# A change to a kernel

A Trainium2 kernel in Tile. Each change is traced through the code before it is run; then its result is given, and at the end why.

## The inputs

From the reference program:

~~~python
kernel_name = 'mk_conv_attn_hybrid_d2_conv_nchw128_f0ea8f'
~~~

The reference program's inputs, by name, type and shape:

~~~text
x: float32 [4, 128, 64, 64]
L0_conv_w_off: float32 [18, 128, 3, 3]
L0_conv_b_off: float32 [18]
L0_conv_w_mask: float32 [9, 128, 3, 3]
L0_conv_b_mask: float32 [9]
L0_conv_weight: float32 [128, 128, 3, 3]
L0_conv_bias: float32 [128]
L1_attn_rx_theta: float32 [8]
L1_attn_ry_theta: float32 [8]
L1_attn_w_comb: float32 [128, 128]
L1_attn_b_comb: float32 [128]
L1_attn_w1: float32 [512, 8]
L1_attn_b1: float32 [512]
L1_attn_w2: float32 [128, 512]
L1_attn_b2: float32 [128]
L1_attn_g1: float32 [128]
L1_attn_beta1: float32 [128]
L1_attn_g2: float32 [128]
L1_attn_beta2: float32 [128]
L1_ffn_router_w: float32 [128, 8]
L1_ffn_router_b: float32 [8]
L1_ffn_expert_w: float32 [8, 128, 128]
L1_ffn_expert_b: float32 [8, 128]
~~~

## The kernel

This version passes the check below. Parts that the changes do not touch are left out, as marked.

~~~python
import math
from contextlib import ExitStack
import concourse.bass as bass
import concourse.tile as tile
from concourse import mybir
from concourse.masks import make_identity
from concourse._compat import with_exitstack
F32 = mybir.dt.float32
I32 = mybir.dt.int32
F32R = mybir.dt.float32r
AF = mybir.ActivationFunctionType
ALU = mybir.AluOpType
AX = mybir.AxisListType
PE = mybir.EngineType.PE
DVE = mybir.EngineType.DVE
SP = mybir.EngineType.SP
POOL = mybir.EngineType.Pool
PSUM = bass.MemoryType.PSUM
DRAM = bass.MemoryType.DRAM
P = 128
C = 128
HH = 64
WW = 64
NPOS = HH * WW
NBLK = NPOS // P
CH = 512
NCH = NPOS // CH
KK = 9
HEADS = 16
HD = 8
NGRP = 4
FFN = 512
NE = 8
TW = WW + 3
LO = -2.0
HI = HH + 0.5
ROUND = 12582912.0
LAG = 2
LOTS = ([range(8)], [range(8)], [range(4), range(4, 8)], [[c] for c in range(8)])
NP2 = 7
NV = 3
NF2 = 11
NST = 3
NET = 2
NQV = 4
NCU = 2
QW = HD + 1
QG = 4 * QW
QL = QG
QR = HEADS * QW
PI2_A = 6.28125
PI2_B = 2.0 * math.pi - PI2_A
SIN = (-0.1666666596354223, 0.00833324210801853, -0.00019822735835019672, 2.6347445557912756e-06)
class Beside:
    STEP = 1.82
    RATE = 0.44
    LATE = 0.50
    def __init__(self):
        self.now = self.credit = self.dve = self.pool = self.bank = 0.0
        self.lock = None
        self.rate = self.RATE
        self.fills = 1
        self.queue = []
        self.deferred = []
    def later(self, when, emit):
        self.deferred.append((when, emit))
    def flush(self, until=None):
        while self.deferred:
            due = min(self.deferred, key=lambda d: d[0])
            if until is not None and due[0] > until:
                return
            self.deferred.remove(due)
            due[1]()
    def add(self, name, gen, rank, first=False):
        job = dict(name=name, gen=gen, rank=rank, late=not first, ready=self.now, need=None)
        if self._next(job):
            self.queue.append(job)
            self._sort()
    def _sort(self):
        self.queue.sort(key=lambda j: (j["rank"], j["late"]))
    def _next(self, job):
        job["need"] = next(job["gen"], None)
        return job["need"] is not None
    def _run(self, job):
        pe, dve, lat, hold, _ = job["need"]
# ... lines 86 to 100 left out
    def _fits(self, job, backlog):
        pe, dve, lat, hold, after = job["need"]
        if max(job["ready"], after) > self.now + 0.3:
            return False
        if (dve or not pe) and self.dve - self.now > backlog:
            return False
        return not pe or hold is None or not (
            self.lock not in (None, job) or (self.lock is None and self.bank > self.now + 0.4)
        )
# ... lines 110 to 124 left out
    def rank(self, name, rank):
        for j in self.queue:
            if j["name"] == name:
                j["rank"] = rank
        self._sort()
    def has(self, name):
        return any(j["name"] == name for j in self.queue)
    def force(self, name):
        def begin(job):
            pe, dve, lat, hold, after = job["need"]
            return max(self.now, job["ready"], after, self.dve - 2.0, self.bank if pe else 0.0)
# ... lines 136 to 145 left out
    def gathered(self):
        self.pool = max(self.pool, self.now + 0.3) + 3.9
        return self.pool + 2.8
    def powered(self):
        self.pool = max(self.pool, self.dve + 0.2) + 1.1
        self.floor = self.pool + 0.3
    def drain(self, name=None):
        while True:
            self.flush()
            left = [j for j in self.queue if name is None or j["name"] == name]
            if not left:
                return
            job = left[0] if left[0]["need"][3] is None else self.lock or left[0]
            self._run(job)
FREE = -1.0
def need(pe=0.0, dve=0.0, lat=0.0, hold=False, after=0.0):
    return pe, dve, lat, hold, after
def ve(n, ops=1):
    return ops * (0.17 + n / 960.0)
MM256 = 0.44
MM128 = 0.23
def tr(n):
    return 0.13 + 0.115 * n
# ... lines 169 to 191 left out
):
    nc = tc.nc
    NB = x.shape[0]
    xf = x.rearrange("b c h w -> b c (h w)")
    of = out.rearrange("b c h w -> b c (h w)")
    cpool = ctx.enter_context(tc.tile_pool(name="const", bufs=1))
    big = ctx.enter_context(tc.tile_pool(name="big", bufs=1))
    work = ctx.enter_context(tc.tile_pool(name="work", bufs=2))
    dram = ctx.enter_context(tc.tile_pool(name="table", bufs=1, space=DRAM))
    ps_s = ctx.enter_context(tc.tile_pool(name="ps_s", bufs=3, space=PSUM))
    ps_a = ctx.enter_context(tc.tile_pool(name="ps_a", bufs=1, space=PSUM))
    ps_m = ctx.enter_context(tc.tile_pool(name="ps_m", bufs=1, space=PSUM))
# ... lines 204 to 209 left out
    def misc(name):
        if alone:
            return ps_s.tile([P, 2, 512], F32, tag="sc", name=name)[:, 0, :]
        return ps_m.tile([P, 512], F32, tag="misc", name=name)
    def by_columns(dst, lhsT, rhs, start, stop):
        for c in range(0, P, 32):
            nc.tensor.matmul(
                dst[c : c + 32], lhsT=lhsT[:, c : c + 32], rhs=rhs, start=start, stop=stop
            )
    ident = cpool.tile([P, P], F32, name="ident")
    make_identity(nc, ident)
    expo = cpool.tile([P, 4], F32, name="expo")
    nc.vector.memset(expo, -0.5)
    not_yet = []
    def fill(t, ap, late):
        def emit():
            nc.scalar.dma_start(out=t, in_=ap)
        if late:
            not_yet.append(emit)
        else:
            emit()
    def load(ap, shape, name, late=False):
        t = cpool.tile(shape, F32, name=name)
        fill(t, ap, late)
        return t
    def load_bc(ap, n, name, late=False):
        t = cpool.tile([P, n], F32, name=name)
        fill(t, ap.to_broadcast([P, n]), late)
        return t
    gm = load(gmean, [P, P], "gm")
    NTAB = 2
    tabs = [dram.tile([TW * TW + 1, 2 * C], F32, name=f"tab{i}") for i in range(NTAB)]
    def borders(tab, queue):
        zero = work.tile([P, 4, 4, P], F32, tag="st", name="zero", bufs=NST)
        zero = zero.rearrange("p r h x -> p r (h x)")[:TW, :2, : 2 * C]
        nc.gpsimd.memset(zero, 0.0)
        tv = tab[: TW * TW].rearrange("(y x) c -> y x c", x=TW)
        queue.dma_start(out=tab[TW * TW :], in_=zero[:1, 0])
        for s in (0, TW - 2):
            queue.dma_start(out=tv[s : s + 2].rearrange("y x c -> x y c"), in_=zero)
            queue.dma_start(out=tv[2 : TW - 2, s : s + 2, :], in_=zero[: TW - 4])
    borders(tabs[0], nc.scalar)
    wom_sb = cpool.tile([P, KK, 32], F32, name="wom_sb")
    nc.vector.memset(wom_sb, 0.0)
    nc.scalar.dma_start(out=wom_sb[:, :, :27], in_=wom)
    bom_sb = cpool.tile([P, 1], F32, name="bom_sb")
# ... lines 256 to 266 left out
    vec_sb = cpool.tile([P, 6, C], F32, name="vec_sb")
# ... lines 268 to 270 left out
    rw_sb = cpool.tile([P, 32], F32, name="rw_sb")
# ... lines 272 to 276 left out
    w1_4 = work.tile([32, FFN], F32, tag="f2", name="w1_4", bufs=NF2)
    for i in range(4):
        fill(w1_4[HD * i : HD * (i + 1), :], w1, True)
    is_lo = cpool.tile([32, 1], F32, name="is_lo")
    is_hi = cpool.tile([32, 1], F32, name="is_hi")
    pick = ident[:32, :32].rearrange("p (r l d) -> p l r d", l=2, d=HD)
    w1_h = work.tile([32, FFN], F32R, tag="f2", name="w1_h", bufs=NF2)
    w1_x = cpool.tile([32, FFN], F32R, name="w1_x")
    down = cpool.tile([P, NE], F32, name="down")
# ... lines 286 to 290 left out
        yield need(dve=2 * cost)
        for part in (PI2_A, PI2_B):
            nc.vector.scalar_tensor_tensor(a, n, -part, a, ALU.mult, ALU.add)
        yield need(dve=3 * cost)
        nc.vector.tensor_scalar(n, a, -1.0, -math.pi / 2.0, ALU.mult, ALU.add)
        nc.vector.scalar_tensor_tensor(a, a, -math.pi / 2.0, n, ALU.add, ALU.max)
        yield need(dve=2 * cost)
        nc.vector.tensor_tensor(n, a, a, ALU.mult)
        nc.vector.tensor_scalar(r, n, -SIN[-1], None, ALU.mult)
        yield need(dve=(len(SIN) - 1) * cost)
        for c in SIN[-2::-1]:
            nc.vector.scalar_tensor_tensor(r, r, -c, n, ALU.add, ALU.mult)
        yield need(dve=cost)
        nc.vector.scalar_tensor_tensor(dst, r, -1.0, a, ALU.add, ALU.mult)
    def rsqrt(dst, var, eps, n, tag):
        t = work.tile([P, n], F32, tag=tag, name=tag)
        nc.vector.tensor_scalar(t, var, eps, None, ALU.add)
        beside.later(
            beside.dve, lambda: nc.gpsimd.tensor_tensor(dst, t, expo[:, :n], ALU.pow)
        )
        beside.powered()
    cry = cpool.tile([P, HD], F32, name="cry")
    cry_n = cpool.tile([P, HD], F32, name="cry_n")
    cry_r = cpool.tile([P, HD], F32, name="cry_r")
    def settle():
        nc.vector.tensor_reduce(is_hi, pick[:, 0], AX.XY, ALU.add)
        nc.vector.tensor_reduce(is_lo, pick[:, 1], AX.XY, ALU.add)
        nc.vector.tensor_copy(w1_h, w1_4)
        nc.vector.tensor_tensor(w1_4, w1_4, w1_h.bitcast(F32), ALU.subtract)
        nc.vector.tensor_scalar(w1_h, w1_h.bitcast(F32), is_hi, None, ALU.mult)
        nc.vector.scalar_tensor_tensor(w1_x, w1_4, is_lo, w1_h.bitcast(F32), ALU.mult, ALU.add)
        for _ in cosine(cry, ry_sb, cry_n, cry_r, 0.0):
            pass
    NFX = 1
    fxs = []
    for i in range(NFX):
        t = big.tile([P, 4, QR], F32, name=f"fx{i}")
        nc.gpsimd.memset(t, 0.0)
        h = t[:, :, : HEADS * QW].rearrange("p j (h d) -> p j h d", d=QW)
        nc.gpsimd.memset(h[:, :, :, HD : HD + 1], 1.0)
        fxs.append((t, h))
    def parked(shape, name, n=2):
        return [
            [dram.tile(shape, F32, name=f"{name}{i}_{c}") for c in range(NCH)] for i in range(n)
        ]
# ... lines 336 to 342 left out
    partd = [[dram.tile([P, CH], F32, name=f"part{g}_{c}") for c in range(NCH)] for g in range(NGRP)]
    smd = [dram.tile([32, KK, 4, 4, P], F32, name=f"smd{i}") for i in range(2)]
    etd = {}
    def group_norm(b, xc, got):
        st = work.tile([P, 8, 6], F32, tag="gn_st", name=f"gn_st{b}")
# ... lines 348 to 350 left out
        yield need(dve=0.3, lat=0.3)
        mv = work.tile([P, 2], F32, tag="gn_mv", name=f"gn_mv{b}")
        nc.vector.bn_aggr(mv, st)
        yield need(pe=0.31, dve=0.4, lat=0.3)
        pm = misc(f"gn_pm{b}")
        nc.tensor.matmul(pm[:, 0:1], lhsT=gm, rhs=mv[:, 0:1], start=True, stop=True)
        mg = work.tile([P, 1], F32, tag="gn_mg", name=f"gn_mg{b}")
        nc.vector.tensor_copy(mg, pm[:, 0:1])
        d = work.tile([P, 1], F32, tag="gn_d", name=f"gn_d{b}")
        nc.vector.tensor_tensor(d, mv[:, 0:1], mg, ALU.subtract)
        nc.vector.scalar_tensor_tensor(d, d, d, mv[:, 1:2], ALU.mult, ALU.add)
        yield need(pe=0.31, dve=0.2, lat=0.2)
        pv = misc(f"gn_pv{b}")
        nc.tensor.matmul(pv[:, 0:1], lhsT=gm, rhs=d, start=True, stop=True)
        rs = work.tile([P, 1], F32, tag="gn_rs", name=f"gn_rs{b}")
        rsqrt(rs, pv[:, 0:1], 1e-5, 1, "gn_t")
        got.extend((mg, rs))
    def spare(name):
        t = work.tile([P, 4, 4, P], F32, tag="et", name=name, bufs=NET)
        return t.rearrange("p r h x -> p (r h x)")
    def corner_table(b, xc, mg, rs, tab):
        tv = tab[: TW * TW].rearrange("(y x) (k c) -> y x k c", x=TW, c=C)
        for ch in range(NBLK // 8):
            yield need(dve=ve(1024), lat=0.3)
            part = xc[:, 1024 * ch : 1024 * (ch + 1)]
            nc.vector.tensor_scalar(part, part, mg, rs, ALU.subtract, ALU.mult)
            if b == 0 and ch == 3:
                tok = spare(f"tok{b}_{ch}").rearrange("p (i c) -> p i c", c=C)[:, :8]
            else:
                tok = work.tile([P, 3, 4 * C], F32, tag="v", name=f"tok{b}_{ch}", bufs=NV)
                tok = tok.rearrange("p k (q c) -> p (k q) c", c=C)[:, :8]
            for i in range(0, 8, 4):
                yield need(pe=tr(4), dve=ve(512), lat=FREE)
                pt = misc(f"tok_ps{b}_{ch}_{i}")
                for n in range(4):
                    j = 8 * ch + i + n
                    nc.tensor.transpose(
                        pt[:, C * n : C * (n + 1)], xc[:, P * j : P * (j + 1)], ident
                    )
                nc.vector.tensor_copy(
                    tok[:, i : i + 4, :], pt.rearrange("p (i c) -> p i c", c=C)
                )
            def put(ch=ch, tok=tok):
                for par in range(2):
                    for k in range(2):
                        y0 = 16 * ch + par + 2 - k
                        queue = nc.scalar if b == 0 and par == 1 and ch < 3 else nc.sync
                        queue.dma_start(
                            out=tv[y0 : y0 + 15 : 2, 2 : 2 + WW, k].rearrange("y x c -> x y c"),
                            in_=tok[WW * par : WW * (par + 1)],
                        )
            beside.later(beside.dve, put)
    def offsets(b, xn, idx, wt, rest):
        xn3 = xn.rearrange("p (h w) -> p h w", w=WW)
        HB = NBLK // 2
        def temp(name, n, half):
            return work.tile([P, HB, n], F32, tag="p2", name=f"{name}{b}_{half}", bufs=NP2)
        def products(half, got):
            for n, k in enumerate((4, 0, 1, 2, 3, 5, 6, 7, 8)):
                for top in range(0, 8, 4):
                    last = n == KK - 1 and top == 4
                    yield need(pe=MM256, dve=ve(512) if last else 0.0, lat=0.2 if last else FREE, hold=not last)
                    if n == 0 and top == 0:
                        po = misc(f"om_ps{b}_{half}")
                        p3 = po.rearrange("p (h w) -> p h w", w=WW)
                    dy, dx = k // 3 - 1, k % 3 - 1
                    for c in range(4):
                        r0 = 32 * half + 8 * c
                        ra, rb_ = max(r0 + top, -dy), min(r0 + top + 4, HH - dy)
                        ca, cb = max(0, -dx), min(WW, WW - dx)
                        nc.tensor.matmul(
                            p3[32 * c : 32 * (c + 1), ra - r0 : rb_ - r0, ca:cb],
                            lhsT=wom_sb[:, k, :],
                            rhs=xn3[:, ra + dy : rb_ + dy, ca + dx : cb + dx],
                            start=(n == 0 and top == 0), stop=last,
                        )
            oc = work.tile([P, 512], F32, tag="p2", name=f"oc{b}_{half}", bufs=NP2)
            nc.vector.tensor_scalar(oc, po, bom_sb, None, ALU.add)
            yield need(pe=tr(4), dve=ve(432), lat=0.2)
            om = temp("om", 27, half)
            got.append(om)
            pt = misc(f"oc_ps{b}_{half}")
            for i in range(4):
                nc.tensor.transpose(
                    pt[:, P * i : P * (i + 1)], oc[:, P * i : P * (i + 1)], ident
                )
            nc.vector.tensor_copy(
                om.rearrange("p (c i) k -> p i c k", i=4),
                pt.rearrange("p (i c k) -> p i c k", c=4, k=32)[:, :, :, :27],
            )
        def rows_and_weights(half, om):
            blk = slice(HB * half, HB * (half + 1))
            yield need(dve=ve(288, 2))
            mk = temp("mk", KK, half)
            nc.scalar.activation(mk, om[:, :, 18:27], AF.Exp, scale=-1.0)
            p = om[:, :, 0:18]
            nc.vector.tensor_tensor(p, p, grid_sb[:, blk, :], ALU.add)
            nc.vector.tensor_scalar(p, p, LO, HI, ALU.max, ALU.min)
            yield need(dve=ve(288, 3))
            fl, up, ix = temp("fl", 18, half), temp("up", 18, half), temp("ix", KK, half)
            nc.vector.tensor_scalar(fl, p, ROUND, None, ALU.add)
            nc.vector.tensor_scalar(fl, fl, ROUND, None, ALU.subtract)
            nc.vector.tensor_tensor(up, fl, p, ALU.is_gt)
            yield need(dve=ve(288, 2))
            nc.vector.tensor_tensor(fl, fl, up, ALU.subtract)
            nc.vector.tensor_tensor(p, p, fl, ALU.subtract)
            yield need(dve=ve(144, 3) + 0.6)
            def of_axis(t, a):
                return t.rearrange("p j (k a) -> p j k a", a=2)[:, :, :, a]
            nc.vector.tensor_scalar(mk, mk, 1.0, None, ALU.add)
            nc.vector.reciprocal(mk, mk)
            nc.vector.tensor_scalar(
                ix, of_axis(fl, 0), float(TW), 2.0 * TW + 2.0, ALU.mult, ALU.add
            )
            nc.vector.tensor_tensor(idx[:, blk, :], ix, of_axis(fl, 1), ALU.add)
            yield need(dve=ve(288))
            nc.vector.tensor_scalar(up, p, -1.0, 1.0, ALU.mult, ALU.add)
            for dy in range(2):
                yield need(dve=ve(144, 3), lat=0.2)
                nc.vector.tensor_tensor(ix, of_axis(p if dy else up, 0), mk, ALU.mult)
                for dx in range(2):
                    nc.vector.tensor_tensor(
                        wt[:, blk, :, 2 * dx + dy], ix, of_axis(p if dx else up, 1), ALU.mult
                    )
        got = []
        yield from products(0, got)
        yield from rows_and_weights(0, got[0])
        yield from products(1, got)
        rest.append(rows_and_weights(1, got[1]))
    def deform(b, tab, idx, wt, rest):
        units = [
            (ch, kg, j) for ch in range(NCH) for kg in range(3) for j in range(4 * ch, 4 * ch + 4)
        ]
        ahead = []
        issued = 0
        def early(n):
            return b == 0 and n < 3 * 12
        def gather(last):
            nonlocal issued
            while issued < len(units) and issued <= last + (4 if early(issued) else 2):
                n = issued
                issued += 1
                _, kg, j = units[n]
                if early(n) and n % 5 > 2:
                    v = spare(f"v{b}_{j}_{kg}")[:, : 12 * C].rearrange("p (k q) -> p k q", k=3)
                else:
                    v = work.tile([P, 3, 4 * C], F32, tag="v", name=f"v{b}_{j}_{kg}", bufs=NV)
                for k in range(3):
                    kk = 3 * kg + k
                    nc.gpsimd.indirect_dma_start(
                        out=v[:, k, :], out_offset=None, in_=tab,
                        in_offset=bass.IndirectOffsetOnAxis(ap=idx[:, j, kk : kk + 1], axis=0),
                    )
                ahead.append((v, beside.gathered()))
        sent = 0.0
        moved = []
        gather(-1)
        for n, (ch, kg, j) in enumerate(units):
            progress[b] = 0.1 + 0.9 * n / len(units)
            if b == 0 and n == 36:
                yield need(dve=5.0)
                settle()
            while not ahead:
                yield need(lat=0.5)
            v, landed = ahead.pop(0)
            v4 = v.rearrange("p k (q c) -> p (k q) c", c=C)
            w12 = wt[:, j, 3 * kg : 3 * kg + 3, :].rearrange("p k q -> p (k q)")
            yield need(dve=ve(1536), after=landed)
            nc.vector.tensor_tensor(v4, v4, w12[:, :, None].to_broadcast([P, 12, C]), ALU.mult)
            if moved:
                yield need(pe=0.01, dve=ve(384))
                moved.pop()()
            yield need(dve=ve(768) + ve(384))
            nc.vector.tensor_tensor(v[:, :, : 2 * C], v[:, :, : 2 * C], v[:, :, 2 * C :], ALU.add)
            nc.vector.tensor_tensor(v[:, :, :C], v[:, :, :C], v[:, :, C : 2 * C], ALU.add)
            if b == 0 and ch < 2:
                if n % 12 == 0:
                    while len(summed) < ch:
                        yield need(lat=0.5)
                    sT = big.tile([P, KK, CH], F32, tag="xs", name=f"sT_first{ch}")
                yield need(pe=tr(3), lat=FREE, hold=True)
                pt = misc(f"sT_ps{j}_{kg}")
                for k in range(3):
                    nc.tensor.transpose(pt[:, P * k : P * (k + 1)], v[:, k, :C], ident)
                def move(sT=sT, kg=kg, i=j % 4, pt=pt):
                    nc.vector.tensor_copy(
                        sT[:, 3 * kg : 3 * kg + 3, P * i : P * (i + 1)],
                        pt[:, : 3 * P].rearrange("p (k c) -> p k c", c=P),
                    )
                moved.append(move)
                beside.later(beside.now + 0.8, lambda n=n: gather(n))
                if n % 12 == 11:
                    yield need(pe=0.01, dve=ve(384))
                    moved.pop()()
                    featuring.append(True)
                    beside.add("prepare", convolved(b, ch, sT), 0.5, True)
                    if ch == 0:
                        yield from rest
                continue
            yield need(dve=ve(384))
            if j % 4 == 0:
                beside.flush(sent)
                tr9 = work.tile([P, 4, 4, 4, 32], F32, tag="st", name=f"tr{b}_{ch}_{kg}", bufs=NST)
            for k in range(3):
                nc.vector.transpose(
                    out=tr9[:, k, :, j % 4, :],
                    in_=v[:, k, :C].rearrange("p (c i) -> p c i", i=32),
                )
            beside.later(beside.dve, lambda n=n: gather(n))
            if j % 4 < 3:
                continue
            while kg == 0 and len(featuring) > 1:
                yield need(lat=1.0)
            def put(ch=ch, kg=kg, tr9=tr9):
                for o in range(4):
                    nc.sync.dma_start(
                        out=smd[ch % 2][:, 3 * kg : 3 * kg + 3, :, o].rearrange(
                            "i k c n -> i (k c) n"
                        ),
                        in_=tr9[32 * o : 32 * (o + 1), :3].rearrange("p k c j t -> p (k c) (j t)"),
                    )
            sent = beside.dve
            beside.later(sent, put)
            if kg == 2:
                while len(summed) < ch if b == 0 else featuring:
                    yield need(lat=1.0)
                featuring.append(True)
                beside.later(
                    beside.dve + 0.1,
                    lambda ch=ch: beside.add("prepare", convolved(b, ch), 0.5, True),
                )
        while featuring:
            yield need(lat=1.0)
    def convolved(b, ch, sT=None):
        xr = work.tile([P, CH], F32, tag="p2", name=f"xr{b}_{ch}", bufs=NP2)
        nc.sync.dma_start(out=xr, in_=xf[b, :, CH * ch : CH * (ch + 1)])
        in_order = sT is not None
        if not in_order:
            yield need(lat=2.5)
            sT = big.tile([P, KK, CH], F32, tag="xs", name=f"sT{b}_{ch}")
        def get(kg):
            for c in range(4):
                nc.sync.dma_start(
                    out=sT[32 * c : 32 * (c + 1), 3 * kg : 3 * kg + 3],
                    in_=smd[ch % 2][:, 3 * kg : 3 * kg + 3, c].rearrange("i k o n -> i k (o n)"),
                )
        if not in_order:
            get(0)
            yield need(lat=6.0)
            get(1)
            yield need(lat=4.0)
        for k in range(KK):
            if k == 2 and not in_order:
                get(2)
            for hf in range(2):
                last = k == KK - 1 and hf == 1
                yield need(pe=MM256, dve=ve(128, 4) if last else 0.0, lat=0.2 if last else FREE, hold=not last)
                if k == 0 and hf == 0:
                    po = misc(f"conv_ps{b}_{ch}")
                by_columns(
                    po[:, 256 * hf : 256 * (hf + 1)], wconv_sb[:, k, :],
                    sT[:, k, 256 * hf : 256 * (hf + 1)], k == 0 and hf == 0, last,
                )
        summed.append(True)
        for o in range(4):
            of_block = xr.rearrange("p (j o t) -> p j o t", o=4, t=32)[:, :, o]
            if in_order:
                of_block = xr[:, P * o : P * (o + 1)].rearrange("p (j t) -> p j t", t=32)
            nc.vector.scalar_tensor_tensor(
                of_block, po[:, P * o : P * (o + 1)].rearrange("p (j t) -> p j t", t=32), bconv_sb,
                of_block, ALU.add, ALU.add,
            )
        yield need(pe=tr(4), dve=ve(512))
        pt = misc(f"x2_ps{b}_{ch}")
        for k in range(4):
            nc.tensor.transpose(pt[:, P * k : P * (k + 1)], xr[:, P * k : P * (k + 1)], ident)
        x2 = work.tile([P, 4, C], F32, tag="p2", name=f"x2_{b}_{ch}", bufs=NP2)
        nc.vector.tensor_copy(x2, pt.rearrange("p (i c) -> p i c", c=C))
        beside.later(beside.dve, lambda: nc.sync.dma_start(out=x2d[b][ch], in_=x2))
        mean = work.tile([P, 4], F32, tag="lt_m", name=f"mean{b}_{ch}")
        rstd = work.tile([P, 4], F32, tag="lt_r", name=f"rstd{b}_{ch}")
        yield from features(b, ch, x2, mean, rstd)
    def layer_norm_stats(src, mean, rstd, tag):
        mv = work.tile([P, 4, 2], F32, tag=f"{tag}_mv", name=f"{tag}_mv")
        for i in range(4):
            if i % 2 == 0:
                yield need(dve=2 * (ve(128) + 0.15))
            st = work.tile([P, 6], F32, tag=f"{tag}_st", name=f"{tag}_st", bufs=4)
            nc.vector.bn_stats(st, src[:, i, :])
            nc.vector.bn_aggr(mv[:, i, :], st)
        yield need(dve=0.2, lat=0.2)
        nc.vector.tensor_copy(mean, mv[:, :, 0])
        rsqrt(rstd, mv[:, :, 1], 1e-5, 4, f"{tag}_t")
    def normalized(dst, src, mean, rstd):
        for i in range(4):
            nc.vector.tensor_scalar(
                dst[:, i, :], src[:, i, :], mean[:, i : i + 1], rstd[:, i : i + 1],
                ALU.subtract, ALU.mult,
            )
    def features(b, ch, x2, mean, rstd):
        yield from layer_norm_stats(x2, mean, rstd, "lt")
        def temp(name, shape=(P, 4 * C), dt=F32):
            return work.tile(list(shape), dt, tag="p2", name=f"{name}{b}_{ch}", bufs=NP2)
        fx, f4 = fxs[ch % NFX]
        xt, a, n, r = temp("xt"), temp("ra"), temp("rn"), temp("rr")
        yield need(dve=ve(128, 4))
# ... lines 657 to 661 left out
        yield need(dve=ve(512, 2))
# ... lines 663 to 668 left out
        yield need(dve=ve(64, 7))
# ... lines 670 to 672 left out
        yield need(dve=ve(64, 7), lat=0.2)
# ... lines 674 to 677 left out
        def put_values():
            for g in range(NGRP):
                nc.sync.dma_start(out=fqd[b % 2][ch][g], in_=fx[:, :, QG * g : QG * g + QL])
        beside.later(beside.dve + 2.0, put_values)
        yield need(pe=tr(4), dve=ve(512, 2))
# ... lines 683 to 688 left out
        def put(part, fT):
            kd = kTd[b % 2][ch].rearrange("(h l r d) n -> l r h d n", l=2, r=2, d=HD)
            qd = qTd[b % 2][ch].rearrange("(h r l d) n -> l r h d n", l=2, r=2, d=HD)
            for rep in range(2):
                nc.sync.dma_start(out=kd[part, rep], in_=fT)
                nc.sync.dma_start(out=qd[part, rep], in_=fT)
        beside.later(beside.dve - ve(512), lambda: put(0, hi))
        beside.later(beside.dve, lambda: put(1, lo))
        prepared[b, ch] = beside.dve + 9.0
        featuring.pop(0)
    def prepare(b):
        xs = big.tile([P, KK, CH], F32, tag="xs", name=f"xc{b}")
# ... lines 701 to 708 left out
        yield need(lat=8.0)
        got = []
        yield from group_norm(b, xc, got)
        yield from corner_table(b, xc, *got, tab)
        while not_yet:
            not_yet.pop(0)()
        idx = work.tile([P, NBLK, KK], I32, tag="idx", name=f"idx{b}", bufs=1)
        wt = work.tile([P, NBLK, KK, 4], F32, tag="wt", name=f"wt{b}", bufs=1)
# ... lines 717 to 721 left out
    def bc4(v):
        return v[:, None, :].to_broadcast([P, 4, C])
    def temp2(name, shape=(P, 4, C)):
        return work.tile(list(shape), F32, tag="f2", name=name, bufs=NF2)
    def transposed(src, tag, got):
        yield need(pe=tr(4), dve=ve(512), lat=0.2)
        pt = misc(f"{tag}_ps")
        for i in range(4):
            nc.tensor.transpose(pt[:, P * i : P * (i + 1)], src[:, i, :], ident)
        t = temp2(f"{tag}T", (P, 512))
        nc.vector.tensor_copy(t, pt)
        got.append(t)
    def attention_out(b, ch, r, aT, a4):
        yield need(dve=ve(512))
        nc.vector.tensor_tensor(r, r, bc4(b_comb), ALU.add)
        yield need(dve=ve(512), lat=0.2)
        nc.vector.tensor_tensor(aT, aT, a4.rearrange("p i c -> p (i c)"), ALU.mult)
        for i in range(4):
            if i % 2 == 0:
                yield need(pe=2 * MM128, dve=ve(512) if i else 0.0, lat=0.0 if i else FREE, hold=not i)
            if i == 0:
                po = misc(f"ao_ps{b}_{ch}")
            by_columns(
                po[:, C * i : C * (i + 1)], aT[:, P * i : P * (i + 1)], wcomb_sb, True, True
            )
        nc.vector.tensor_tensor(r, r, po.rearrange("p (i c) -> p i c", c=C), ALU.add)
        m = work.tile([P, 4], F32, tag="ln_m", name=f"m1{b}_{ch}")
        rs = work.tile([P, 4], F32, tag="ln_r", name=f"r1{b}_{ch}")
        yield from layer_norm_stats(r, m, rs, "ln")
        yield need(dve=ve(128, 4))
        normalized(a4, r, m, rs)
        yield need(dve=ve(512, 2), lat=0.2)
        nc.vector.tensor_tensor(a4, a4, bc4(g1), ALU.mult)
        nc.vector.tensor_tensor(a4, a4, bc4(beta1), ALU.add)
    def feed_forward(b, ch, x4, a4):
        z3 = [
            work.tile([P, 4, HD], F32, tag=f"zf{k}", name=f"zf{k}{b}_{ch}") for k in range(3)
        ]
        zf = z3[0]
        yield need(dve=3 * ve(32))
        nc.vector.tensor_copy(zf, a4[:, :, :HD])
        yield from cosine(zf, *z3, ve(32))
        zx = work.tile([P, 4, 4, HD], F32, tag="zx", name=f"zx{b}_{ch}")
        yield need(dve=ve(32, 4), lat=0.2)
        nc.vector.tensor_tensor(zf, zf, cry[:, None, :].to_broadcast([P, 4, HD]), ALU.mult)
        nc.vector.tensor_copy(zx[:, :, 0, :].bitcast(F32R), zf)
        nc.vector.tensor_tensor(zx[:, :, 2, :].bitcast(F32R), zf, zx[:, :, 0, :], ALU.subtract)
        nc.vector.tensor_copy(zx[:, :, 1::2, :], zx[:, :, 0::2, :])
        yield need(pe=tr(4), dve=ve(512), lat=0.2)
        pz = misc(f"z_ps{b}_{ch}")
        for i in range(4):
            nc.tensor.transpose(
                pz[:32, P * i : P * (i + 1)], zx[:, i].rearrange("p l d -> p (l d)"), ident
            )
        zT = work.tile([32, 512], F32R, tag="f2", name=f"zT{b}_{ch}", bufs=NF2)
        nc.vector.tensor_copy(zT, pz[:32, :])
        hT = []
        for f in range(FFN // P):
            yield need(pe=0.43, dve=ve(512), lat=FREE if f < 3 else 0.2)
            ph = misc(f"h_ps{b}_{ch}_{f}")
            nc.tensor.matmul(ph, lhsT=w1_x[:, P * f : P * (f + 1)], rhs=zT, start=True, stop=True)
            h = temp2(f"h{b}_{ch}_{f}", (P, 512))
            nc.vector.tensor_scalar(h, ph, b1_sb[:, f : f + 1], 0.0, ALU.add, ALU.max)
            hT.append(h)
        yield need(dve=ve(512))
        nc.vector.tensor_tensor(a4, a4, bc4(b2), ALU.add)
        for i in range(4):
            for f in range(FFN // P):
                if f % 2 == 0:
                    last = i == 3 and f == 2
                    yield need(pe=2 * MM128, dve=ve(512) if last else 0.0, lat=0.0 if last else FREE, hold=not last)
                if i == 0 and f == 0:
                    pf = misc(f"f_ps{b}_{ch}")
                by_columns(
                    pf[:, C * i : C * (i + 1)], hT[f][:, P * i : P * (i + 1)], w2_sb[:, f, :],
                    f == 0, f == FFN // P - 1,
                )
        nc.vector.tensor_tensor(a4, a4, pf.rearrange("p (i c) -> p i c", c=C), ALU.add)
        m = work.tile([P, 4], F32, tag="ln_m", name=f"m2{b}_{ch}")
        rs = work.tile([P, 4], F32, tag="ln_r", name=f"r2{b}_{ch}")
        yield from layer_norm_stats(a4, m, rs, "ln")
        yield need(dve=ve(128, 4))
        normalized(a4, a4, m, rs)
        yield need(dve=ve(512, 2))
        nc.vector.tensor_tensor(a4, a4, bc4(g2), ALU.mult)
        nc.vector.tensor_tensor(a4, a4, bc4(beta2), ALU.add)
        yield need(dve=ve(512))
        nc.vector.tensor_tensor(x4, x4, a4, ALU.add)
    def experts(b, ch, x4):
        m = work.tile([P, 4], F32, tag="ln_m", name=f"m3{b}_{ch}")
        rs = work.tile([P, 4], F32, tag="ln_r", name=f"r3{b}_{ch}")
        yield from layer_norm_stats(x4, m, rs, "ln")
        yield need(dve=ve(128, 4), lat=0.2)
        u = temp2(f"u{b}_{ch}")
        normalized(u, x4, m, rs)
        got = []
        yield from transposed(u, f"u{b}_{ch}", got)
        uT = got.pop()
        def small(name, n=NE):
            return work.tile([P, 4, n] if n > 1 else [P, 4], F32, tag=name, name=f"{name}{b}_{ch}")
        def bcx(t):
            return t[:, :, None].to_broadcast([P, 4, NE])
        lg, ex, eq, gt = small("lg"), small("ex"), small("eq"), small("gt")
        mx, sm = small("mx", 1), small("sm", 1)
        down4 = down[:, None, :].to_broadcast([P, 4, NE])
        yield need(pe=MM128, dve=ve(128), lat=0.2)
        pl = misc(f"l_ps{b}_{ch}")
        for i in range(4):
            nc.tensor.matmul(
                pl[32 * i : 32 * (i + 1), :P], lhsT=rw_sb, rhs=uT[:, P * i : P * (i + 1)],
                start=True, stop=True,
            )
        lT = work.tile([P, P], F32, tag="lT", name=f"lT{b}_{ch}")
        nc.vector.tensor_copy(lT, pl[:, :P])
        yield need(pe=tr(1), dve=ve(32, 3), lat=2.0)
        pt = misc(f"lt_ps{b}_{ch}")
        nc.tensor.transpose(pt[:, :P], lT, ident)
        nc.vector.tensor_tensor(
            lg, pt[:, :P].rearrange("p (i e) -> p i e", e=32)[:, :, :NE],
            rb_sb[:, None, :].to_broadcast([P, 4, NE]), ALU.add,
        )
        nc.vector.tensor_reduce(mx, lg, AX.X, ALU.max)
        nc.vector.tensor_tensor(lg, lg, bcx(mx), ALU.subtract)
        nc.scalar.activation(ex, lg, AF.Exp)
        for rnd in range(2):
            yield need(dve=ve(32, 7), lat=0.2)
            nc.vector.tensor_reduce(mx, ex, AX.X, ALU.max)
            nc.vector.tensor_tensor(eq, ex, bcx(mx), ALU.is_equal)
            nc.vector.tensor_tensor(eq, eq, down4, ALU.mult)
            nc.vector.tensor_reduce(sm, eq, AX.X, ALU.max)
            nc.vector.tensor_tensor(eq, bcx(sm), down4, ALU.is_equal)
            if rnd == 0:
                nc.vector.tensor_tensor(gt, ex, eq, ALU.mult)
                nc.vector.scalar_tensor_tensor(ex, eq, -2.0, ex, ALU.mult, ALU.add)
            else:
                nc.vector.tensor_tensor(lg, ex, eq, ALU.mult)
                nc.vector.tensor_tensor(gt, gt, lg, ALU.add)
        yield need(dve=ve(32, 3), lat=0.2)
        nc.vector.tensor_reduce(sm, gt, AX.X, ALU.add)
        nc.vector.reciprocal(sm, sm)
        nc.vector.tensor_tensor(gt, gt, bcx(sm), ALU.mult)
        yield need(pe=tr(4), dve=ve(512), lat=0.2)
        pg = misc(f"g_ps{b}_{ch}")
        for i in range(4):
            nc.tensor.transpose(pg[:NE, P * i : P * (i + 1)], gt[:, i, :], ident)
        gT = temp2(f"gT{b}_{ch}", (NE, 512))
        nc.vector.tensor_copy(gT, pg[:NE, :])
        for i in range(4):
            if i % 2 == 0:
                yield need(pe=2 * MM128, dve=ve(512) if i else 0.0, lat=FREE, hold=not i)
            if i == 0:
                pb = misc(f"eb_ps{b}_{ch}")
            nc.tensor.matmul(
                pb[:, C * i : C * (i + 1)], lhsT=gT[:, P * i : P * (i + 1)], rhs=eb_sb,
                start=True, stop=True,
            )
        nc.vector.tensor_tensor(x4, x4, pb.rearrange("p (i c) -> p i c", c=C), ALU.add)
        for i in range(4):
            ws = [temp2(f"eo{b}_{ch}_{i}_{hf}") for hf in range(2)]
            for hf in range(2):
                for part in range(2):
                    yield need(pe=MM256, dve=ve(512) if part else 0.0, lat=FREE, hold=not part)
                    if part == 0:
                        pe = misc(f"e_ps{b}_{ch}_{i}_{hf}")
                    e0 = 4 * hf + 2 * part
                    by_columns(
                        pe[:, 256 * part : 256 * (part + 1)], uT[:, P * i : P * (i + 1)],
                        ew_sb[:, e0 : e0 + 2, :].rearrange("p e c -> p (e c)"), True, True,
                    )
                nc.vector.tensor_tensor(
                    ws[hf], pe.rearrange("p (e c) -> p e c", c=C),
                    gt[:, i, 4 * hf : 4 * (hf + 1), None].to_broadcast([P, 4, C]), ALU.mult,
                )
            yield need(dve=ve(512))
            w = ws[0]
            nc.vector.tensor_tensor(w, w, ws[1], ALU.add)
            yield need(dve=ve(256) + ve(128, 2), lat=0.2)
            nc.vector.tensor_tensor(w[:, :2, :], w[:, :2, :], w[:, 2:4, :], ALU.add)
            nc.vector.tensor_tensor(w[:, 0, :], w[:, 0, :], w[:, 1, :], ALU.add)
            nc.vector.tensor_tensor(x4[:, i, :], x4[:, i, :], w[:, 0, :], ALU.add)
        got = []
        yield from transposed(x4, f"y{b}_{ch}", got)
        y = got.pop()
        beside.later(
            beside.dve,
            lambda: nc.sync.dma_start(out=of[b, :, CH * ch : CH * (ch + 1)], in_=y),
        )
    def finish(b, ch):
        x4 = temp2(f"x4_{b}_{ch}")
        nc.sync.dma_start(out=x4, in_=x2d[b][ch])
        rows = atd[b][ch].rearrange("g (h d) n -> (g h) d n", d=32)
        aT = temp2(f"aT{b}_{ch}", (P, CH))
        nc.sync.dma_start(out=aT, in_=rows[:, :HD])
        rd = work.tile([P, CH // HD], F32, tag="rd", name=f"rd{b}_{ch}")
        nc.sync.dma_start(out=rd, in_=rows[:, HD].rearrange("h (q n) -> h q n", q=HD))
        r = temp2(f"r{b}_{ch}")
        nc.sync.dma_start(out=r, in_=xtd[b][ch])
        yield need(lat=4.0)
        yield need(dve=0.6, lat=0.1)
        nc.vector.reciprocal(rd, rd)
        yield need(lat=3.5)
        nc.sync.dma_start(out=rdd[b][ch].rearrange("h q n -> (h q) n"), in_=rd)
        yield need(lat=6.0)
        a4 = temp2(f"a4_{b}_{ch}")
        nc.sync.dma_start(
            out=a4.rearrange("p i c -> p (i c)"),
            in_=rdd[b][ch].rearrange("h q n -> h (q n)")[:, None, :].to_broadcast([HEADS, HD, CH]),
        )
        yield from attention_out(b, ch, r, aT, a4)
        yield from feed_forward(b, ch, x4, a4)
        yield from experts(b, ch, x4)
    def park_context(b, g, sc, cu):
        def put():
            nc.sync.dma_start(out=atd[b][sc][g], in_=cu)
            groups[b, sc] = groups.get((b, sc), 0) + 1
            if groups[b, sc] == NGRP:
                done.append((b, sc))
                if len(active) < 2:
                    beside.add("finish", finishing(), 1 + len(active))
        beside.later(beside.dve, put)
    def park_sums(g, sc, cu, when):
        def put():
            nc.sync.dma_start(out=partd[g][sc], in_=cu)
            storing.discard((g, sc))
        storing.add((g, sc))
        beside.later(when, put)
    def turn(es, run, t):
        b, g, sc = runs[run][:3]
        st = work.tile([P, 4, 4, P], F32, tag="st", name=f"st{run}_{t}", bufs=NST)
        beside.dve = max(beside.dve, beside.now + 0.9)
        for pr in range(2):
            nc.vector.transpose(
                out=st[:, :, 2 * pr : 2 * pr + 2, :].rearrange("p o h (q j) -> p o (h q) j", j=32),
                in_=es[pr].rearrange("p h (q o i) -> p o (h q) i", o=4, i=32),
            )
            beside.dve += ve(1024)
        slot = etd_slot(g, sc, t)
        def put():
            nc.sync.dma_start(
                out=slot.rearrange("p o x -> p (o x)"), in_=st.rearrange("p o h x -> p (o h x)")
            )
            turning.discard((g, sc, t))
        turning.add((g, sc, t))
        beside.later(beside.dve, put)
    def etd_slot(g, sc, t):
        key = g, t // 4 % 3, t // 4 - sc, t % 4
        if key not in etd:
            etd[key] = dram.tile([P, 4, 4 * P], F32, name="etd" + "_".join(map(str, key)))
        return etd[key]
    room = [NET]
    asking = []
    def granted(emit):
        if room[0]:
            room[0] -= 1
            emit()
        else:
            asking.append(emit)
    def returned():
        if asking:
            asking.pop(0)()
        else:
            room[0] += 1
    def fetch_values(run):
        b, g, _ = runs[run][:3]
        for giver in takes[run]:
            q = work.tile([P, 4, QG], F32, tag="qv", name=f"qv{run}_{giver}", bufs=NQV)
            nc.sync.dma_start(
                out=q.rearrange("p t x -> p (t x)"),
                in_=fqd[b % 2][giver][g].rearrange("(o i) t x -> i o (t x)", o=4),
            )
            values[run, giver] = q
    def fetch(run, giver, kt):
        _, g, sc = runs[run][:3]
        t = 4 * sc + kt
        if (g, giver, t) in turning:
            beside.flush()
        e = work.tile([P, 4, 4, P], F32, tag="et", name=f"et{run}_{giver}_{kt}", bufs=NET)
        nc.sync.dma_start(
            out=e.rearrange("p r h x -> p r (h x)"),
            in_=etd_slot(g, giver, t).rearrange("(r i) o x -> i o r x", i=32),
        )
        fetched[run, giver, kt] = e, beside.now + 16.0
    def from_turned(run, acc):
        for giver in takes[run]:
            qv = values.pop((run, giver)).rearrange("p t x -> p (t x)")
            for kt in range(4):
                while (run, giver, kt) not in fetched:
                    yield need(lat=1.0)
                e, landed = fetched.pop((run, giver, kt))
                for half in range(2):
                    yield need(pe=MM256, hold=None, after=landed)
                    for t in (2 * half, 2 * half + 1):
                        for h in range(4):
                            at = QG * t + QW * h
                            nc.tensor.matmul(
                                acc[32 * h : 32 * h + QW, P * kt : P * (kt + 1)],
                                lhsT=qv[:, at : at + QW],
                                rhs=e[:, :, h, 32 * t : 32 * (t + 1)],
                                start=False, stop=False,
                            )
                returned()
    keys, queries, values = {}, {}, {}
    turning, storing = set(), set()
    landing = {}
    fetched = {}
    groups, done, active = {}, [], []
    def finishing():
        active.append(True)
        while done:
            yield from finish(*done.pop(0))
        active.pop()
    def load_keys(key, slot):
        b, g, c = key
        k = work.tile([P, CH], F32R, tag=f"kT{slot}", name=f"kT{b}_{g}_{c}", bufs=1)
        nc.sync.dma_start(out=k.bitcast(F32), in_=kTd[b % 2][c][P * g : P * (g + 1)])
        q = work.tile([P, 4, QL], F32, tag=f"qf{slot}", name=f"qf{b}_{g}_{c}", bufs=1)
        nc.sync.dma_start(out=q, in_=fqd[b % 2][c][g])
        keys[key] = (k, q)
        landing[key] = beside.now + 8.0
    def load_queries(run):
        b, g, sc = runs[run][:3]
        if run not in queries and (b, sc) in prepared:
            q = work.tile([P, CH], F32R, tag="qT", name=f"qT{run}", bufs=3)
            nc.sync.dma_start(out=q.bitcast(F32), in_=qTd[b % 2][sc][P * g : P * (g + 1)])
            queries[run] = q
            landing[run] = beside.now + 4.0
    def scores(run, t):
        b, g = runs[run][:2]
        ps = [
            ps_s.tile([P, 2, 512], F32, tag="sc", name=f"sc{run}_{t}_{pr}") for pr in range(2)
        ]
        kT, qT = keys[b, g, t // 4][0], queries[run]
        for i in range(4):
            h = 32 * i
            nc.tensor.matmul(
                ps[i // 2][:, i % 2, :],
                lhsT=kT[h : h + 32, P * (t % 4) : P * (t % 4 + 1)],
                rhs=qT[h : h + 32, :],
                start=True, stop=True,
            )
        es = []
        for pr in range(2):
            e = work.tile([P, 2, 512], F32, tag="e", name=f"e{run}_{t}_{pr}", bufs=6)
            nc.scalar.activation(e, ps[pr], AF.Exp, scale=1.0 / math.sqrt(HD))
            es.append(e)
        return es
    def context(acc, run, t, es, had):
        b, g, _, ts, _ = runs[run]
        qf = keys[b, g, t // 4][1]
        flat = qf.rearrange("p t x -> p (t x)")
        width = 32 if t == ts[0] else QW
        for h in range(4):
            first = QG * (t % 4) + QW * h
            nc.tensor.matmul(
                acc[32 * h : 32 * h + width, :],
                lhsT=flat[:, first : first + width],
                rhs=es[h // 2][:, h % 2, :],
                start=(t == ts[0]), stop=(t == ts[-1] and had is None),
            )
        if t == ts[-1] and had is not None:
            by_columns(acc, ident, had, False, True)
    WHOLE, FIRST, MORE, LAST = range(4)
    runs = []
    gives, takes = set(), {}
    def gifts(b, g, sc):
        first = (4 if g == NGRP - 1 else 3) if b == 0 else 0
        return [sc + 1] if first <= sc < NCH - 1 else []
    def add_run(b, g, sc, chunks, kind):
        takes[len(runs)] = [i for i in range(sc) if sc in gifts(b, g, i)] if kind == WHOLE else []
        given = [4 * c + i for c in gifts(b, g, sc) for i in range(4)] if kind in (WHOLE, LAST) else []
        ts = [
            4 * c + i for c in chunks for i in range(4)
            if c not in takes[len(runs)] and 4 * c + i not in given
        ]
        length = len(ts) + len(given)
        for k, t in enumerate(given):
            ts.insert((k + 1) * length // (len(given) + 1), t)
            gives.add((len(runs), t))
        runs.append((b, g, sc, ts, kind))
    def extend(g, had, new, kind):
        for sc in had:
            add_run(0, g, sc, new, kind)
        for sc in new:
            add_run(0, g, sc, [*had, *new], FIRST)
    for c in range(2):
        for g in range(NGRP):
            extend(g, range(c), [c], MORE)
    for c in range(2, 4):
        for g in range(2):
            extend(g, range(c), [c], MORE)
    opening = len(runs)
    for g in range(2, NGRP):
        extend(g, range(2), [2, 3], MORE)
    for sc in range(4):
        add_run(0, NGRP - 1, sc, [4, 5], MORE)
    for g in (3, 0, 1, 2):
        for sc in range(4):
            add_run(0, g, sc, range(6 if g == 3 else 4, 8), LAST)
        for sc in range(4, 8):
            add_run(0, g, sc, range(NCH), WHOLE)
    for b in range(1, NB):
        for part in LOTS[b]:
            for g in range(NGRP):
                for sc in part:
                    add_run(b, g, sc, range(NCH), WHOLE)
    steps = [(run, t) for run, r in enumerate(runs) for t in r[3]]
    ends = [0]
    for r in runs:
        ends.append(ends[-1] + len(r[3]))
    of_batch = {runs[i][0]: ends[i + 1] for i in range(len(runs))}
    touched = {}
    for n, (run, t) in enumerate(steps):
        b, g, sc = runs[run][:3]
        touched.setdefault((b, g, t // 4), []).append(n)
    loads, held = [], {}
    for n, key in sorted((n, k) for k, ns in touched.items() for n in ns):
        if key in held.values():
            continue
        if len(held) < NCH:
            slot, after = len(held), -1
        else:
            def idle(slot):
                ns = touched[held[slot]]
                coming = [m for m in ns if m >= n]
                return (-min(coming[0] - n, 60) if coming else -60), max(m for m in ns if m < n)
            slot = min(held, key=idle)
            after = idle(slot)[1]
        held[slot] = key
        loads.append((key, slot, after, n))
    def load_next(n, wanted=()):
        for load in loads[:8]:
            key, slot, after, _ = load
            if key[:1] + key[2:] not in prepared or prepared[key[0], key[2]] > beside.now:
                continue
            if any(l[1] == slot for l in loads[: loads.index(load)]):
                continue
            if n > after + (0 if key in wanted else 1):
                loads.remove(load)
                load_keys(key, slot)
# ... lines 1161 to 1164 left out
        def missing():
            return any(l[0] in wanted and l[3] <= step for l in loads)
# ... lines 1167 to 1176 left out
    with tc.manual_schedule(engines={PE, DVE, SP, POOL}):
        alone.append(True)
        beside.add("prepare", prepare(0), 2)
        while (0, 0) not in prepared:
            beside.force("prepare")
        beside.flush()
        alone.clear()
        while n < len(steps):
            if issued < len(steps) and issued <= n + LAG and at_hand(issued, n):
                es.append(scores(*steps[issued]))
                issued += 1
            elif issued <= n:
# ... lines 1189 to 1215 left out
            if t == ts[0]:
                if kind in (MORE, LAST):
                    if (g, sc) in storing:
                        beside.flush()
                    cu = work.tile([P, 512], F32, tag="cu", name=f"cu{run}", bufs=NCU)
# ... lines 1221 to 1223 left out
                acc = ps_a.tile([P, 512], F32, tag="acc", name=f"acc{run}")
# ... lines 1225 to 1242 left out
            by_act = run < opening
            context(acc, run, t, es.pop(0), cu if by_act and kind == MORE else None)
            n += 1
            if at == 0 and takes[run]:
# ... lines 1247 to 1251 left out
            if kind in (WHOLE, FIRST):
                cu = work.tile([P, 512], F32, tag="cu", name=f"cu{run}", bufs=NCU)
# ... lines 1254 to 1261 left out
            else:
                park_sums(g, sc, cu, beside.now + 3.0 if by_act else beside.dve)
        alone.append(True)
        beside.drain()
def host_layout(i):
    import numpy as np
    def a(name):
        return np.asarray(i[name])
    def taps(w):
        return w.transpose(1, 2, 3, 0).reshape(C, KK, -1)
    def row(name):
        return a(name).reshape(1, -1)
# ... lines 1274 to 1278 left out
    ch = np.arange(C)
# ... lines 1280 to 1307 left out
def kernel(**inputs):
# ... lines 1309 to 1314 left out
    for name, t in host_layout(inputs).items():
        arrays[f"in_{name}_dram"] = t
        args.append(
            nc.dram_tensor(
# ... lines 1319 to 1322 left out
    args.append(nc.dram_tensor("out_0_dram", shape, F32, kind="ExternalOutput").ap())
# ... lines 1324 to 1328 left out
~~~

## The check

Each version is built for the chip and then run in the instruction-level simulator with its race detector on. The run must end, and the outputs must be finite and agree with the reference within bounds. A version can fail by a data race, a semaphore race, a deadlock, NaN or inf, wrong values, a read of memory that it has not written, or a refusal by the build. The simulator fills memory that was never written with NaN and refuses most reads of bytes that still belong to an earlier tile. Tile gives a tile its slot at its first write; tiles of one tag take their slots in the order in which the code first writes them, while other ready work may be reordered; a deadlock over slots is found when the kernel is built. The race detector takes semaphore waits and drains, with what follows from them, as order. Queue order serves between TensorE's matmuls and transposes, except in the row-tile case below; on another engine it does not order a compute instruction's write after an earlier compute instruction's read, whatever the distance. It also counts as data races, when nothing orders them, two engines on one PSUM bank and 32-partition quadrant, reads included; two matmuls from different row tiles of one tiling mode into one bank and quadrant; and two Pool instructions in which different Q7 cores both read or both write the same 16 partitions, the cores being counted from each operand's start partition. A wait on an engine's compute instruction covers its earlier compute instructions. Most reads of SBUF or PSUM bytes last written under another tensor's name are refused, padding included.

## Change 1, to the kernel above

~~~diff
--- before.py
+++ after.py
@@ -484,7 +484,7 @@
         ahead = []
         issued = 0
         def early(n):
-            return b == 0 and n < 3 * 12
+            return b == 0
         def gather(last):
             nonlocal issued
             while issued < len(units) and issued <= last + (4 if early(issued) else 2):
@@ -523,7 +523,7 @@
             yield need(dve=ve(768) + ve(384))
             nc.vector.tensor_tensor(v[:, :, : 2 * C], v[:, :, : 2 * C], v[:, :, 2 * C :], ALU.add)
             nc.vector.tensor_tensor(v[:, :, :C], v[:, :, :C], v[:, :, C : 2 * C], ALU.add)
-            if b == 0 and ch < 2:
+            if b == 0:
                 if n % 12 == 0:
                     while len(summed) < ch:
                         yield need(lat=0.5)
@@ -928,8 +928,12 @@
             in_=rdd[b][ch].rearrange("h q n -> h (q n)")[:, None, :].to_broadcast([HEADS, HD, CH]),
         )
         yield from attention_out(b, ch, r, aT, a4)
+        while heavy:
+            yield need(lat=1.0)
+        heavy.append(True)
         yield from feed_forward(b, ch, x4, a4)
         yield from experts(b, ch, x4)
+        heavy.pop()
     def park_context(b, g, sc, cu):
         def put():
             nc.sync.dma_start(out=atd[b][sc][g], in_=cu)
@@ -1024,7 +1028,7 @@
     turning, storing = set(), set()
     landing = {}
     fetched = {}
-    groups, done, active = {}, [], []
+    groups, done, active, heavy = {}, [], [], []
     def finishing():
         active.append(True)
         while done:
~~~

### Trace

1. The hunks, in order.
- Hunk 1: `early(n)` becomes true for all 96 units of batch 0 (8 × 3 × 4), not 36. It touches the look-ahead in `gather` and tags "v" (NV=3) and "et" (NET=2, through `spare`).
- Hunk 2: the TensorE transpose path covers ch 0..7 of batch 0, not 0..1. It touches `sT_first{ch}` (tag "xs", bufs=1), `misc` PSUM, `moved`, `summed` and `rest`; batch 0 no longer uses `tr9` or `smd`.
- Hunk 3: a `heavy` lock around `feed_forward` and `experts`.
- Hunk 4: declares `heavy`.

2. Slot rotation in `gather`. `gather(-1)` issues while issued <= 3, so units 0..3. `gather(n)` issues up to n+4. Units with n%5 in 0,1,2 take "v", those with 3,4 take "et". Any five consecutive units hold 3 "v" and 2 "et" slots. Unit n+4 reuses the slot of n-1, whose transposes are already emitted on PE. Last: `gather(91)` issues unit 95, 95%5=0, tag "v". Taken alone, the rotation closes.

3. Other users of "et". `fetch` allocates `work.tile(..., tag="et", bufs=NET)` on `nc.sync`, counted by `room = [NET]`. `spare` does not touch `room`. Before the change the last spare was unit 34; now it is unit 94 (ch 7, kg 2). Can a `fetch` be emitted while spares still hold slots?
- In batch 0, `takes` is non-empty only for kind WHOLE, sc 4..7. For g=3, first=4: sc=5 takes from giver 4. For g=0: sc=4 takes from giver 3.
- The first WHOLE run follows `add_run(0, 3, sc, range(6, 8), LAST)`, which needs keys of chunk 7.
- `load_next` skips a key unless (b, c) is in `prepared`, and `prepared[0, 7]` is set at the end of `features(0, 7)`. That follows `convolved(0, 7)`, added at n=95 after the last `move`.
- So in run order every batch-0 spare has been consumed before a taking run starts. The `granted(fetch)` call site is left out; the `turn` that fills the slot needs scores of those late runs too. The "et" users are separated by `prepared`.

4. Tag "xs", one slot. Holders: `xc0`, then `sT_first0..7`. `while len(summed) < ch` holds the allocation until `convolved(0, ch-1)` has emitted its 18 `by_columns` groups and run `summed.append(True)`. For ch=7 it needs 7 entries. The first write is a DVE `move`, which waits for release by matmuls emitted earlier on PE. At n%12==11 `moved.pop()()` empties the list before `beside.add`, so all 12 moves precede the reads: 3 kg × 4 blocks × [3,128] cover [9,512]. For ch=1, `rest` runs after `products(1)`, which reads `xc0`, as the order `yield from products(1, got)` before `rest.append` fixes. No cycle forms here.

5. The `misc` bank. Outside `alone`, `ps_m` has one slot. `pt` is written by transposes under `need(pe=tr(3), lat=FREE, hold=True)`, and read by `move` one unit later, after `need(pe=0.01, dve=ve(384))` with hold False. Could another job allocate "misc" between the two and block PE? `_fits` refuses a PE step with non-None hold when `self.lock not in (None, job)`. `from_turned` uses `hold=None` but writes `acc`. `drain` prefers `self.lock`. The lines setting `lock` (`_run`) and the body of `force` are left out.
- While locked, deform may spin on `while not ahead`; the gathers come from `beside.later` and need no bank.
- At n=36, `settle()` now runs with the lock held; it is DVE work on SBUF constants loaded by `not_yet`, with no PSUM.
- The `summed` wait at n%12==0 comes after the release at n%12==11, so `convolved` can take the bank.

6. Values. With `sT` passed, `in_order` is true and block o of `po` adds to `xr[:, P*o:P*(o+1)]`. `move` places block `j % 4` at those columns, and `idx[:, j]`, `wt[:, j]` index by j. For ch=5: j=20..23, positions 2560..3071, matching `xf[b, :, 512*5:512*6]`. Layout holds for every ch.

7. Removed work. Batch 0 drops `while kg == 0 and len(featuring) > 1`, which guarded `smd`, now unused there. Two `features` may overlap: `convolved(ch+1)` cannot start until 12 more units pass, and ties sort stably at rank 0.5. With NFX=1, `put_values` is deferred by 2.0, far less than 12 units' time. "p2" holds 7 slots; one chunk uses xr, x2 and about six temps, xr being freed early. Batch 1 starts after `while featuring` empties, with `sent = 0.0` and `smd` written before `get`. Overlap pressure on "p2" remains a possible build deadlock, not a shown one.

8. The `heavy` lock. It is trace-time state; it reorders emission only. Does a waiter starve the holder? A waiter sits after `attention_out`, whose last PE step has hold False, so it holds no bank lock. In `drain`, `left[0]` is run repeatedly: if the waiter sorts first, its `need(lat=1.0)` has hold False, `self.lock or left[0]` picks it again, and the loop would spin for ever. Job A has rank 1 + 0 = 1, job B rank 2 (or both added before `active` changes: `add` runs `_next` at once, so `active` is current). If A finishes one chunk, starts another, and reaches the lock while B holds it, A spins ahead of B. With b=3 in single-chunk lots, chunks complete 4 runs apart, so both jobs can be live at the end. Whether `_run` re-sorts is left out.

9. Weighing. Data hazards are ordered by Tile, layouts hold, and "et", "xs" and "misc" close on `prepared`, `summed` and `lock`. The largest risk is the spin in step 8: during `drain`, A at rank 1 runs to its end, popping `done`; if B holds `heavy` at that moment and A has or gains a chunk, tracing never ends. This needs a particular state at the final step, which the printed lines do not fix. The riskiest new access is the spare `v` in "et" up to unit 94, closed by the `prepared` test in `load_next`. The forecast is a pass, with a hang as the main alternative.

Verdict before the run: it passes the check (chance of passing: 57 in 100).

### Result

The version passed the check. It also gave the right result on a Trainium2 chip.

## Why change 1 passed

A near version deadlocked:

~~~text
DeadlockException: Deadlock detected!
Tile v3_3_0_48042 (needed by I-48045, InstDMACopy from kernel.py::500) is waiting for a slot of tag 'v' of pool 'work' (bufs=3); all of that tag's slots are held by v3_0_0_47762, v3_1_0_47772, v3_2_0_47935.
Tile h1_3_2_47805 (needed by I-47806, InstTensorScalarPtr from kernel.py::784) is waiting for a slot of tag 'f2' of pool 'work' (bufs=11); all of that tag's slots are held by a4_1_2_45201, a4_1_3_46403, h1_2_0_45829, h1_2_1_45850, h1_2_2_46978, h1_3_0_47743, h1_3_1_47784, x4_1_2_45002, x4_1_3_46224, zT1_2_45793, zT1_3_47609.
[cut]
~~~

From that version to this one:

~~~diff
--- before.py
+++ after.py
@@ -929,6 +929,10 @@
         )
         yield from attention_out(b, ch, r, aT, a4)
+        while heavy:
+            yield need(lat=1.0)
+        heavy.append(True)
         yield from feed_forward(b, ch, x4, a4)
         yield from experts(b, ch, x4)
+        heavy.pop()
     def park_context(b, g, sc, cu):
         def put():
@@ -1025,5 +1029,5 @@
     landing = {}
     fetched = {}
-    groups, done, active = {}, [], []
+    groups, done, active, heavy = {}, [], [], []
     def finishing():
         active.append(True)
~~~

Tag "f2" has `NF2 = 11` slots, and `len(active) < 2` lets two `finishing` jobs run. In `feed_forward` one job allocates `zT` and four `h` tiles beside `x4` and `a4`, 7 in all; no `h` is read until all four exist.

The message shows both jobs there. Chunk 1_2 holds `x4`, `a4`, `zT` and three `h` (6), chunk 1_3 holds `x4`, `a4`, `zT` and two `h` (5), and `h1_3_2` waits. Its write reads `ph`, so it likely keeps the single "misc" bank from the fourth matmul of 1_2, which would free `zT1_2`. The "v" wait is likely VectorE stalled behind this; the message is cut.

The deciding rule comes from the code and the message: live tiles of a tag must fit `bufs`. `while heavy: yield need(lat=1.0)` admits one job. The other holds at most `x4`, `aT`, `r`, `a4`: 7 + 4 = 11. In `experts` the holder needs `x4`, `u`, `uT`, `gT` and two `eo` tiles, with `y` only at the end.

The first kernel has the same `feed_forward` without the lock. No printed line protected it; likely its interleaving did, until the batch-0 hunks shifted it. The chip result comes from its own run.

The trace in hindsight. The pass was reached without the real cause: no step counted "f2". Steps 8 and 9 ranked the `heavy` lock as the largest risk, though it is what makes the version build. Steps 2 to 6 closed "et", "xs", "misc" and layout.

Step 5 is false in "`settle()` now runs with the lock held": unit 35 has 35 % 12 = 11, so its last `move` ran under hold False before unit 36. Step 4's "For ch=1, `rest` runs" is false: the code has `if ch == 0`.

Steps 3, 5 and 8 rested on left-out lines; step 7's margin was a guess. The result settles the `drain` spin and "p2" pressure for these inputs.

To carry over. When a change shifts the timing of interleaved jobs that share a pool tag, or adds a lock around one stage, add up the tiles that the jobs hold together at their peak and compare the sum with `bufs`, with and without the lock.
